# A change to a kernel

A Trainium2 kernel in Tile for eight cores. Each change is traced through the code before it is run; then its result is given, and at the end why.

## The inputs

From the reference program:

~~~python
kernel_name = 'mk_conv_preact_d4_conv_nchw256_r4_baff97'
~~~

The reference program's inputs, by name, type and shape, before any split over the cores:

~~~text
x: bfloat16 [32, 64, 28, 28]
L0_conv_fc1_w: bfloat16 [16, 64]
L0_conv_fc2_w: bfloat16 [256, 16]
L0_conv_fc2_b: bfloat16 [256]
L0_conv_weight: bfloat16 [4, 64, 64, 3, 3]
L1_conv_weight: bfloat16 [64, 64, 3, 3]
L1_conv_w_scale: bfloat16 [4]
L1_conv_ps_scale_p: bfloat16 [4]
L1_conv_ps_scale_n: bfloat16 [4]
L3_conv_w_proj: bfloat16 [192, 64]
L3_conv_b_proj: bfloat16 [192]
L3_conv_gn_w: bfloat16 [64]
L3_conv_gn_b: bfloat16 [64]
L3_conv_w_out: bfloat16 [64, 64]
L3_conv_b_out: bfloat16 [64]
~~~

## The kernel

This version passes the check below.

~~~python
import numpy as np
import ml_dtypes
import concourse.bass as bass
from concourse import mybir
from contextlib import ExitStack
F32 = mybir.dt.float32
BF = mybir.dt.bfloat16
FH = mybir.dt.float16
ALU = mybir.AluOpType
ACT = mybir.ActivationFunctionType
AX = mybir.AxisListType
NS = 4
HN = 392
MAGIC = 1536.0
ALPHA = 37.0 / 64.0
BETA = 56.0
AUG = BETA / (16 * ALPHA)
SUM_LO, SUM_HI = 1e-30, 1e34
def input_shard_spec():
    return {"x": (("core_a", "core_b", "hbm"), None, None, None)}
def _dct_const():
    n = 28
    v = np.arange(n)[:, None].astype(np.float64)
    j = np.arange(n)[None, :].astype(np.float64)
    f = np.cos(np.pi * (0.5 + j) * v / n) / np.sqrt(n) * np.where(v != 0, np.sqrt(2.0), 1.0)
    m = np.einsum("kh,vw->hwkv", f, f).reshape(784, 784)
    return np.ascontiguousarray(m.reshape(8, 98, 784).transpose(1, 0, 2)).astype(np.float16)
def _pack():
    p = np.arange(128)
    g = (p % 64) // 2
    parts = [("gm", (g[:, None] == g[None, :]) * 0.25, False), ("gmn", (g[:, None] == g[None, :]) * -0.25, False)]
    dgm = np.zeros((128, 64))
    dgm[p, p % 64] = np.where(p < 64, 1.0, -1.0)
    parts.append(("dgm", dgm, False))
    lo = (p % 32 < 16).astype(np.float64)
    cols = np.stack([np.where(p < 64, 1.0, -1.0), lo * 2 - 1, -ALPHA * (1 - lo), (p % 32 == 16) * 1.0, AUG * (1 - lo), 2 * AUG * (1 - lo), p < 64, p >= 64], 1)
    parts.append(("cols", cols, False))
    parts.append(("ident", np.eye(128), True))
    pm = np.zeros((128, 4, 128))
    for hf in range(2):
        for c in range(64):
            for t in range(2):
                pm[64 * hf + c, 2 * hf + t, 32 * (c // 16) + 16 * t + c % 16] = 1.0
    parts.append(("perm", pm.reshape(128, 512), True))
    parts.append(("id64", np.abs(dgm), True))
    vm = np.zeros((128, 4, 17))
    for h in range(4):
        vm[32 * h : 32 * h + 16, h] = 1.0
    parts.append(("vmask", vm.reshape(128, 68), True))
    off, where, blocks = 0, {}, []
    for name, a, is_bf in parts:
        if is_bf:
            w = np.ascontiguousarray(a.astype(ml_dtypes.bfloat16)).view(np.float32)
        else:
            w = a.astype(np.float32)
        where[name] = (off, w.shape[1], is_bf)
        blocks.append(w)
        off += w.shape[1]
    return np.ascontiguousarray(np.concatenate(blocks, 1)), where
def kernel(tc, ins, outs):
    nc = tc.nc
    out = outs[0]
    ins = {k: v[tuple(slice(None) for _ in v.shape)] for k, v in ins.items()}
    x = ins["x"]
    V, S, G, PE = nc.vector, nc.scalar, nc.gpsimd, nc.tensor
    pack_np, where = _pack()
    d_pack = nc.inline_tensor(pack_np, name="c_pack")
    d_dct = nc.inline_tensor(_dct_const(), name="c_dct")
    with ExitStack() as es:
        cp = es.enter_context(tc.tile_pool(name="cp", bufs=1))
        wp = es.enter_context(tc.tile_pool(name="wp", bufs=2))
        pp = es.enter_context(tc.tile_pool(name="pp", bufs=4))
        psS = es.enter_context(tc.tile_pool(name="psS", bufs=1, space=bass.MemoryType.PSUM))
        psP = es.enter_context(tc.tile_pool(name="psP", bufs=4, space=bass.MemoryType.PSUM))
        psO = es.enter_context(tc.tile_pool(name="psO", bufs=1, space=bass.MemoryType.PSUM))
        def ct(name, shape, dt=F32):
            return cp.tile(shape, dt, name=name)
        def pst(shape, dt=F32):
            return psP.tile(shape, dt, tag="pre", name="pre")
        xH = ct("xH", [128, NS, HN], BF)
        xD = ct("xD", [128, NS, 784], BF)
        xv = x.rearrange("s c h w -> c s (h w)")
        def ld_h(eng, a, b):
            if b == a + 1:
                eng.dma_start(out=xH[:, a], in_=xv[:, a].rearrange("c (f n) -> f c n", f=2))
            else:
                for f in range(2):
                    eng.dma_start(out=xH[64 * f : 64 * f + 64, a:b], in_=xv[:, a:b, f * HN : f * HN + HN])
        def ld_d(eng, a, b):
            if b == a + 1:
                eng.dma_start(out=xD[:, a], in_=xv[:, a].unsqueeze(0).to_broadcast([2, 64, 784]))
            else:
                for f in range(2):
                    eng.dma_start(out=xD[64 * f : 64 * f + 64, a:b], in_=xv[:, a:b])
        pack = ct("pack", [128, pack_np.shape[1]])
        w0n = ct("w0n", [128, 2, 576], BF)
        fc1n = ct("fc1n", [16, 2, 64], BF)
        fc2n = ct("fc2n", [128, 2, 16], BF)
        fc2T = ct("fc2T", [17, 256], BF)
        w1n = ct("w1n", [128, 576], BF)
        wn = ct("wn", [96, 2, 2, 64], BF)
        won = ct("won", [64, 2, 64], BF)
        rows = ct("rows", [1, 404], BF)
        dct = ct("dct", [98, 8, 784], FH)
        RO = {"b": (0, 192), "gw": (192, 64), "gb": (256, 64), "bo": (320, 64), "sw": (384, 4), "sp": (388, 4), "sn": (392, 4)}
        ld_h(nc.sync, 0, 1)
        nc.scalar.dma_start(out=pack[:], in_=d_pack[:, :])
        ld_d(nc.sync, 0, 1)
        nc.scalar.dma_start(out=fc1n[:], in_=ins["L0_conv_fc1_w"].unsqueeze(1).to_broadcast([16, 2, 64]))
        nc.sync.dma_start(out=fc2n[:], in_=ins["L0_conv_fc2_w"].rearrange("(k p) j -> p k j", p=128))
        nc.scalar.dma_start(out=w0n[:], in_=ins["L0_conv_weight"].rearrange("(kp k2) o i a b -> (k2 o) kp (i a b)", k2=2))
        nc.sync.dma_start(out=w1n[:], in_=ins["L1_conv_weight"].rearrange("o i a b -> o (i a b)").unsqueeze(0).to_broadcast([2, 64, 576]))
        nc.gpsimd.dma_start(out=fc2T[16:17, :], in_=ins["L0_conv_fc2_b"].unsqueeze(0))
        for nm, key in (("sw", "L1_conv_w_scale"), ("sp", "L1_conv_ps_scale_p"), ("sn", "L1_conv_ps_scale_n"), ("b", "L3_conv_b_proj"), ("gw", "L3_conv_gn_w"), ("gb", "L3_conv_gn_b"), ("bo", "L3_conv_b_out")):
            o, n = RO[nm]
            nc.gpsimd.dma_start(out=rows[:, o : o + n], in_=ins[key].unsqueeze(0))
        ld_h(nc.sync, 1, 2)
        ld_d(nc.sync, 1, 2)
        nc.sync.dma_start(out=dct[:], in_=d_dct[:, :, :])
        for b in range(2):
            nc.sync.dma_start(out=wn[:, b], in_=ins["L3_conv_w_proj"][96 * b : 96 * b + 96].unsqueeze(1).to_broadcast([96, 2, 64]))
        nc.sync.dma_start(out=won[:], in_=ins["L3_conv_w_out"].unsqueeze(1).to_broadcast([64, 2, 64]))
        ld_h(nc.sync, 2, 4)
        ld_d(nc.sync, 2, 4)
        def cview(name):
            o, n, is_bf = where[name]
            v = pack[:, o : o + n]
            return v.bitcast(BF) if is_bf else v
        gm, gmn, dgm, cols, ident, id64 = (cview(n) for n in ("gm", "gmn", "dgm", "cols", "ident", "id64"))
        perm = cview("perm").rearrange("p (k m) -> p k m", k=4)
        vmask = cview("vmask").rearrange("p (h d) -> p h d", h=4)
        sgn, sabs, kaug, vaug, qaug, qaug2 = (cols[:, i : i + 1] for i in range(6))
        k2mask = cols[:, 6:8]
        X0 = [ct(f"X0_{s}", [128, 30, 32], FH) for s in range(2)]
        X1 = [ct(f"X1_{s}", [128, 30, 32], FH) for s in range(2)]
        AG = [ct(f"AG_{s}", [128, 6, 64], FH) for s in range(2)]
        HB = [ct(f"HB_{s}", [17, 1], FH) for s in range(NS)]
        VT = [ct(f"VT_{s}", [128, 32], FH) for s in range(2)]
        kR = [ct(f"kR_{s}", [128, 128], FH) for s in range(NS)]
        kZ = [[ct(f"kZ_{s}_{h}", [128, 784], FH) for h in range(4)] for s in range(2)]
        PB = [ct(f"PB_{s}", [128, 768], BF) for s in range(4)]
        PT = [ct(f"PT_{s}", [128, 400 + 112], BF) for s in range(2)]
        epsv = ct("epsv", [1, 3])
        one1 = ct("one1", [1, 128])
        oneb = ct("oneb", [1, 128], BF)
        mhalf = ct("mhalf", [128, 1])
        magic_c = ct("magic_c", [128, 1])
        G.memset(mhalf[:], -0.5)
        V.memset(epsv[:], 0.0)
        V.memset(epsv[:, 1:2], 1e-5)
        V.memset(one1[:], 1.0)
        V.memset(oneb[:], 1.0)
        V.memset(magic_c[:], MAGIC)
        for s in range(NS):
            V.memset(HB[s][:], 1.0)
        for i in range(2):
            for b in (X0[i], X1[i]):
                V.memset(b[:, :, 0:2], 0.0)
                V.memset(b[:, :, 30:32], 0.0)
            V.memset(X0[i][:, 0:1], 0.0)
            V.memset(X0[i][:, 28:30], 0.0)
            V.memset(X1[i][:, 29:30], 0.0)
            V.memset(AG[i][64:128, 3:6], 0.0)
            V.memset(VT[i][:], 0.0)
            G.memset(PT[i][:, 400:512], 1.0)
        def zero_k():
            for s in range(NS):
                G.memset(kR[s][:].bitcast(F32), 0.0)
            yield
            for i in range(2):
                for h in range(4):
                    G.memset(kZ[i][h][:].bitcast(F32), 0.0)
                    yield
        fc1T = ct("fc1T", [128, 16], FH)
        fc2D = ct("fc2D", [17, 4, 2, 64], BF)
        W1 = ct("W1", [128, 6, 128], BF)
        sw32 = ct("sw32", [128, 12])
        sp32 = ct("sp32", [128, 4])
        sc1 = ct("sc1", [128, 4])
        DG = ct("DG", [128, 4, 64], BF)
        corr = ct("corr", [128, 1])
        WQ = ct("WQ", [128, 3, 4, 32], BF)
        brow = ct("brow", [1, 3, 4, 32], BF)
        bq = ct("bq", [128, 3])
        bq4 = ct("bq4", [128, 1])
        bvb = ct("bvb", [128, 4, 17], FH)
        WoT = ct("WoT", [128, 2, 64], BF)
        OT = [ct(f"OT_{s}", [128, 4, 128], BF) for s in range(2)]
        gwb = ct("gwb", [128, 4])
        def prep0():
            p = pst([128, 16], BF)
            PE.transpose(p[:], fc1n[:].rearrange("j d c -> j (d c)"), ident[0:16, 0:16])
            V.tensor_scalar(fc1T[:], p[:], 0.5, None, ALU.mult)
            p = pst([16, 2, 128], BF)
            for k in range(2):
                PE.transpose(p[:, k], fc2n[:, k], ident[:])
            V.tensor_copy(fc2T[0:16], p[:].rearrange("j k o -> j (k o)"))
            for k in range(4):
                V.tensor_copy(fc2D[:, k], fc2T[:, 64 * k : 64 * k + 64].unsqueeze(1).to_broadcast([17, 2, 64]))
        def prep1():
            p = pst([128, 12])
            PE.matmul(p[:], oneb[:], rows[:, 384:396], start=True, stop=True)
            V.tensor_copy(sw32[:], p[:])
            V.tensor_copy(sp32[0:64], sw32[0:64, 4:8])
            V.tensor_copy(sp32[64:128], sw32[64:128, 8:12])
            thr = ct("thr", [128, 3, 4])
            for i in range(3):
                V.tensor_scalar(thr[:, i], sw32[:, 0:4], 0.5 + i, None, ALU.mult)
            w1s = ct("w1s", [128, 4, 144], BF)
            V.tensor_scalar(w1s[:].rearrange("p g f -> p (g f)"), w1n[:], sgn, None, ALU.mult)
            wc = ct("wc", [128, 3, 4, 144], BF)
            for g in range(4):
                for i in range(3):
                    V.tensor_scalar(wc[:, i, g], w1s[:, g], thr[:, i, g : g + 1], None, ALU.is_ge if i == 1 else ALU.is_gt)
            yield
            V.tensor_tensor(wc[:, 0], wc[:, 0], wc[:, 1], ALU.add)
            wr = ct("wr", [128, 4, 144], BF)
            V.tensor_tensor(wr[:], wc[:, 0], wc[:, 2], ALU.add)
            w1q = ct("w1q", [128, 6, 4, 2, 16], BF)
            G.memset(w1q[:, 3:6, :, 1], 0.0)
            wr5 = wr[:].rearrange("p g (c a b) -> p b g c a", a=3, b=3)
            for t in range(3):
                for b in range(3):
                    V.tensor_copy(w1q[:, (0 if t < 2 else 3) + b, :, t % 2], wr5[:, b, :, :, t])
            yield
            for half in range(2):
                p = pst([128, 3, 128], BF)
                for i in range(3):
                    PE.transpose(p[:, i], w1q[:, 3 * half + i].rearrange("p g t c -> p (g t c)"), ident[:])
                S.copy(W1[:, 3 * half : 3 * half + 3], p[:])
            V.reciprocal(sc1[:], sp32[:])
            V.tensor_tensor(sc1[:], sw32[:, 0:4], sc1[:], ALU.mult)
            for g in range(4):
                V.tensor_scalar(DG[:, g], dgm, sp32[:, g : g + 1], None, ALU.mult)
            spd = ct("spd", [128, 4])
            V.tensor_tensor(spd[:], sw32[:, 8:12], sw32[:, 4:8], ALU.subtract)
            V.tensor_reduce(corr[:], spd[:], AX.X, ALU.add)
            V.tensor_scalar(corr[:], corr[:], MAGIC, None, ALU.mult)
        def prep3():
            p = pst([128, 2, 96], BF)
            for b in range(2):
                PE.transpose(p[:, b], wn[:, b].rearrange("r d c -> r (d c)"), ident[0:96, 0:96])
            V.memset(WQ[:, 1:3, :, 16:32], 0.0)
            pv = p[:].rearrange("p b (hh m d) -> p (b hh) m d", hh=2, m=3)
            V.tensor_copy(WQ[:, :, :, 0:16], pv.rearrange("p h m d -> p m h d"))
            V.tensor_copy(WQ[:, 0, :, 16:32], pv[:, :, 0])
            V.memset(brow[:], 0.0)
            rb = rows[:, 0:192].rearrange("o (h m d) -> o m h d", h=4, m=3)
            V.tensor_copy(brow[:, :, :, 0:16], rb)
            V.tensor_copy(brow[:, 0, :, 16:32], rb[:, 0])
            yield
            pb = pst([128, 6 + 68])
            for m in range(3):
                PE.matmul(pb[:, m : m + 1], brow[:, m].rearrange("o h d -> o (h d)"), oneb[:, 0:1], start=m == 0, stop=False, skip_group_check=True)
            for i, nm in enumerate(("gw", "gb", "bo")):
                o, n = RO[nm]
                PE.matmul(pb[:, 3 + i : 4 + i], dup[:, i], oneb[:, 0:1], start=False, stop=False, skip_group_check=True)
            PE.matmul(pb[:, 6:74], oneb[:], brow[:, 2, :, 0:17].rearrange("o h d -> o h d"), start=False, stop=True, skip_group_check=True)
            V.tensor_copy(bq[:], pb[:, 0:3])
            V.tensor_tensor(bq[:, 1:2], bq[:, 1:2], kaug, ALU.add)
            V.tensor_tensor(bq[:, 2:3], bq[:, 2:3], vaug, ALU.add)
            V.tensor_scalar(bq4[:], bq[:, 0:1], 4.0, qaug, ALU.mult, ALU.add)
            V.tensor_copy(gwb[:, 0:3], pb[:, 3:6])
            V.tensor_scalar(gwb[:, 3:4], pb[:, 5:6], 0.5, None, ALU.mult)
            V.memset(bvb[:], 1.0)
            V.tensor_copy(bvb[:, :, 0:16], pb[:, 6:74].rearrange("p (h d) -> p h d", d=17)[:, :, 0:16])
            p = pst([128, 64], BF)
            PE.transpose(p[:], won[:].rearrange("o d c -> o (d c)"), ident[0:64, 0:64])
            V.memset(WoT[:], 0.0)
            for k in range(2):
                V.tensor_copy(WoT[64 * k : 64 * k + 64, k], p[64 * k : 64 * k + 64])
                V.memset(OT[k][64:128, 3], 0.0)
        dup = ct("dup", [1, 3, 128], BF)
        def prep_dup():
            V.tensor_copy(dup[:].rearrange("o k (d c) -> o k d c", d=2), rows[:, 192:384].rearrange("o (k c) -> o k c", k=3).unsqueeze(2).to_broadcast([1, 3, 2, 64]))
        def stats(xin):
            st = wp.tile([128, 6], F32, name="st", bufs=4)
            V.bn_stats(st[:], xin)
            mv = wp.tile([128, 2], F32, name="mv", bufs=4)
            V.bn_aggr(mv[:], st[:])
            V.scalar_tensor_tensor(mv[:, 1:2], mv[:, 0:1], mv[:, 0:1], mv[:, 1:2], ALU.mult, ALU.add)
            yield
            pg = pst([128, 3])
            PE.matmul(pg[:], one1[:], epsv[:], start=True, stop=False, skip_group_check=True)
            PE.matmul(pg[:, 0:2], gm, mv[:], start=False, stop=False, skip_group_check=True)
            PE.matmul(pg[:, 2:3], gmn, mv[:, 0:1], start=False, stop=True, skip_group_check=True)
            g2 = pg
            var = wp.tile([128, 1], F32, name="var", bufs=4)
            V.tensor_scalar(var[:], g2[:, 0:1], g2[:, 2:3], g2[:, 1:2], ALU.mult, ALU.add)
            r = wp.tile([128, 1], F32, name="r", bufs=4)
            G.tensor_tensor(r[:], var[:], mhalf[:], ALU.pow)
            nm = wp.tile([128, 1], F32, name="nm", bufs=4)
            V.tensor_tensor(nm[:], g2[:, 2:3], r[:], ALU.mult)
            yield
            return r, nm, mv
        x1 = [ct(f"x1_{s}", [128, HN]) for s in range(NS)]
        x2 = [ct(f"x2_{s}", [128, HN]) for s in range(NS)]
        x3 = [ct(f"x3_{s}", [128, HN]) for s in range(NS)]
        y3 = [ct(f"y3_{s}", [128, HN]) for s in range(NS)]
        oH = ct("oH", [128, NS, HN], BF)
        okc = ct("okc", [128, NS])
        def stage0(s):
            X = X0[s % 2]
            r, nm, mv = yield from stats(xH[:, s])
            pl = wp.tile([128, 1], FH, name="pl")
            V.tensor_scalar(pl[:], mv[:, 0:1], r[:, 0:1], nm[:, 0:1], ALU.mult, ALU.add)
            ph = pst([16, 1])
            PE.matmul(ph[:], fc1T[:], pl[:], start=True, stop=True)
            V.tensor_scalar(HB[s][0:16], ph[:], 0.0, None, ALU.max)
            py = pst([128, 4])
            for i in range(4):
                PE.matmul(py[:, i : i + 1], fc2D[:, i].rearrange("j d o -> j (d o)"), HB[s][:], start=i == 0, stop=i == 3, skip_group_check=True)
            mx = wp.tile([128, 1], F32, name="mx")
            V.tensor_reduce(mx[:], py[:], AX.X, ALU.max)
            ey = wp.tile([128, 4], F32, name="ey")
            V.tensor_scalar(ey[:], py[:], mx[:, 0:1], None, ALU.subtract)
            S.activation(ey[:], ey[:], ACT.Exp, scale=0.25)
            xd = xD[:, s].rearrange("p (h w) -> p h w", w=28)
            V.tensor_scalar(X[0:64, 1:29, 2:30], xd[0:64], r[0:64, 0:1], nm[0:64, 0:1], ALU.mult, ALU.add)
            V.tensor_scalar(X[64:128, 0:28, 2:30], xd[64:128], r[64:128, 0:1], nm[64:128, 0:1], ALU.mult, ALU.add)
            yield
            sm = wp.tile([128, 1], F32, name="sm")
            V.tensor_reduce(sm[:], ey[:], AX.X, ALU.add)
            V.reciprocal(sm[:], sm[:])
            dg = wp.tile([128, 2, 64], FH, name="dg")
            eo = wp.tile([128, 2, 2], F32, name="eo")
            V.tensor_tensor(eo[:], ey[:].rearrange("p (a b) -> p a b", b=2), k2mask.unsqueeze(1).to_broadcast([128, 2, 2]), ALU.mult)
            V.tensor_reduce(ey[:, 0:2], eo[:], AX.X, ALU.add)
            for kp in range(2):
                V.tensor_scalar(dg[:, kp], id64, ey[:, kp : kp + 1], sm[:, 0:1], ALU.mult, ALU.mult)
            pa = pst([128, 6, 64])
            w0v = w0n[:].rearrange("p kp (i a) -> p kp i a", a=9)
            for t in range(2):
                for dx in range(3):
                    for kp in range(2):
                        PE.matmul(pa[64 * t : 64 * t + 64, dx], w0v[:, kp, :, 3 * t + dx], dg[:, kp], start=dx == 0 and kp == 0, stop=t == 1 and dx == 2 and kp == 1, skip_group_check=True)
            for dx in range(3):
                for kp in range(2):
                    PE.matmul(pa[0:64, 3 + dx], w0v[:, kp, :, 6 + dx], dg[:, kp], start=False, stop=dx == 2 and kp == 1, skip_group_check=True)
            ag = AG[s % 2]
            V.tensor_copy(ag[:, 0:3], pa[:, 0:3])
            (S.copy if s == 0 else V.tensor_copy)(ag[0:64, 3:6], pa[0:64, 3:6])
            yield
            pc = pst([128, HN])
            for sl in range(6):
                for hf in range(2):
                    r0 = 14 * hf + (2 if sl >= 3 else 0)
                    c0 = sl % 3 + 1
                    PE.matmul(pc[64 * hf : 64 * hf + 64], ag[:, sl], X[:, r0 : r0 + 14, c0 : c0 + 28], start=sl == 0, stop=sl == 5)
            V.tensor_tensor(x1[s][:], pc[:], xH[:, s], ALU.add)
            yield
        def stage1(s):
            X = X1[s % 2]
            r, nm, _ = yield from stats(x1[s][:])
            xp = wp.tile([128, 14, 28], FH, name="xp")
            V.tensor_scalar(xp[:], x1[s][:].rearrange("p (h w) -> p h w", w=28), r[:, 0:1], nm[:, 0:1], ALU.mult, ALU.add)
            pA = pst([128, 15, 28])
            PE.matmul(pA[:, 0:14], perm[:, 1], xp[:], start=True, stop=False, skip_group_check=True)
            PE.matmul(pA[:, 1:15], perm[:, 0], xp[:], start=False, stop=False, skip_group_check=True)
            PE.matmul(pA[:, 14:15], perm[:, 3], xp[:, 0:1], start=False, stop=True, skip_group_check=True)
            pB = pst([128, 14, 28])
            PE.matmul(pB[:], perm[:, 2], xp[:], start=True, stop=False, skip_group_check=True)
            PE.matmul(pB[:, 0:13], perm[:, 3], xp[:, 1:14], start=False, stop=True, skip_group_check=True)
            V.tensor_copy(X[:, 0:15, 2:30], pA[:])
            (S.copy if s < 2 else V.tensor_copy)(X[:, 15:29, 2:30], pB[:])
            yield
            qs = [wp.tile([128, 4, HN], FH, name="q", bufs=3) for _ in range(2)]
            items = [(hf, g) for hf in range(2) for g in range(4)]
            n_ev = 0
            for i0 in range(0, 8, 4):
                grp = items[i0 : i0 + 4]
                pcs = [pst([128, HN]) for _ in grp]
                for sl in range(6):
                    for (hf, g), pc in zip(grp, pcs):
                        r0 = 14 * hf + (2 if sl >= 3 else 0)
                        c0 = sl % 3 + 1
                        PE.matmul(pc[:], W1[32 * g : 32 * g + 32, sl], X[32 * g : 32 * g + 32, r0 : r0 + 14, c0 : c0 + 28], start=sl == 0, stop=sl == 5)
                for (hf, g), pc in zip(grp, pcs):
                    if n_ev % 2 and s < 2:
                        S.activation(qs[hf][:, g], pc[:], ACT.Identity, scale=sc1[:, g : g + 1], bias=magic_c[:, 0:1])
                    else:
                        V.tensor_scalar(qs[hf][:, g], pc[:], sc1[:, g : g + 1], MAGIC, ALU.mult, ALU.add)
                    n_ev += 1
                    if g == 3:
                        V.tensor_scalar(qs[hf][:], qs[hf][:], MAGIC + 127.0, MAGIC - 128.0, ALU.min, ALU.max)
                yield
            pq = pst([128, HN])
            for g in range(4):
                for hf in range(2):
                    PE.matmul(pq[64 * hf : 64 * hf + 64], DG[:, g], qs[hf][:, g], start=g == 0, stop=g == 3)
            V.scalar_tensor_tensor(x2[s][:], pq[:], corr[:, 0:1], x1[s][:], ALU.add, ALU.add)
            yield
        def stage2(s):
            xb = wp.tile([128, HN], BF, name="xb")
            (S.copy if s < 2 else G.tensor_copy)(xb[:], x2[s][:])
            pt = pst([98, 4, 128], BF)
            for b in range(4):
                PE.transpose(pt[:, b], xb[:, 98 * b : 98 * b + 98], ident[:])
            xT = wp.tile([98, 4, 128], BF, name="xT")
            (S.copy if s < 2 else V.tensor_copy)(xT[:], pt[:])
            yield
            r, nm, _ = yield from stats(x2[s][:])
            pd = pst([128, HN])
            for i in range(8):
                hf, b = divmod(i, 4)
                for ch in range(2):
                    PE.matmul(pd[64 * ch : 64 * ch + 64], xT[:, b, 64 * hf : 64 * hf + 64], dct[:, i, ch * HN : ch * HN + HN], start=i == 0, stop=i == 7)
            V.scalar_tensor_tensor(x3[s][:], pd[:], r[:, 0:1], x2[s][:], ALU.mult, ALU.add)
            V.scalar_tensor_tensor(x3[s][0:64, 0:1], nm[0:64], 28.0, x3[s][0:64, 0:1], ALU.mult, ALU.add)
            yield
        kT = [ct(f"kT_{s}", [128, 784], FH) for s in range(NS)]
        qA = [ct(f"qA_{s}", [128, 784], FH) for s in range(NS)]
        VV = [ct(f"VV_{s}", [128, 6, 4, 17], BF) for s in range(NS)]
        VR = [ct(f"VR_{s}", [128, 4, 17], BF) for s in range(NS)]
        def stage3(s):
            r, nm, _ = yield from stats(x3[s][:])
            a = wp.tile([128, 2], F32, name="a3")
            b = wp.tile([128, 1], F32, name="b3")
            V.tensor_tensor(a[:, 0:1], r[:], gwb[:, 0:1], ALU.mult)
            V.scalar_tensor_tensor(b[:], nm[:], gwb[:, 0:1], gwb[:, 1:2], ALU.mult, ALU.add)
            xn = wp.tile([128, HN], FH, name="xn3")
            V.tensor_scalar(xn[:], x3[s][:], a[:, 0:1], b[:, 0:1], ALU.mult, ALU.add)
            yield
            q0 = wp.tile([128, 784], FH, name="q0")
            for m in (1, 0):
                for hf in range(2):
                    p = pst([128, HN])
                    c = slice(hf * HN, hf * HN + HN)
                    PE.matmul(p[:], WQ[64 * hf : 64 * hf + 64, m].rearrange("p h d -> p (h d)"), xn[64 * hf : 64 * hf + 64], start=True, stop=True)
                    if m == 0:
                        if s == 0 and hf:
                            S.activation(q0[:, c], p[:], ACT.Identity, scale=4.0, bias=bq4[:, 0:1])
                        else:
                            V.tensor_scalar(q0[:, c], p[:], 4.0, bq4[:, 0:1], ALU.mult, ALU.add)
                    elif s == 0 and hf:
                        S.activation(kT[s][:, c], p[:], ACT.Identity, bias=bq[:, 1:2])
                    else:
                        V.tensor_scalar(kT[s][:, c], p[:], bq[:, 1:2], None, ALU.add)
                yield
            V.tensor_scalar(qA[s][:], q0[:], sabs, qaug2, ALU.mult, ALU.add)
            V.tensor_tensor(qA[s][:], qA[s][:], q0[:], ALU.max)
            for h in range(4):
                r = slice(32 * h, 32 * h + 32)
                (V if h % 2 == 0 else G).tensor_copy(kZ[s % 2][h][r], kT[s][r])
            yield
            pv = [pst([128, 3, 68]) for _ in range(2)]
            for j in range(3):
                for hf in range(2):
                    PE.matmul(pv[hf][:, j], xn[64 * hf : 64 * hf + 64, 128 * j : 128 * j + 128], WQ[64 * hf : 64 * hf + 64, 2, :, 0:17], start=j == 0, stop=j == 2, skip_group_check=True)
            for hf in range(2):
                V.tensor_tensor(VV[s][:, 3 * hf : 3 * hf + 3].rearrange("p j h d -> p j (h d)"), pv[hf][:], bvb[:].rearrange("p h d -> p (h d)").unsqueeze(1).to_broadcast([128, 3, 68]), ALU.add)
            yield
            vt = VT[s % 2]
            for hf in range(2):
                pr = pst([128, 8])
                PE.matmul(pr[:], WQ[64 * hf : 64 * hf + 64, 2].rearrange("p h d -> p (h d)"), xn[64 * hf : 64 * hf + 64, 384:392], start=True, stop=True)
                V.tensor_scalar(vt[:, 8 * hf : 8 * hf + 8], pr[:], bq[:, 2:3], None, ALU.add)
            vtt = wp.tile([128, 32], FH, name="vtt")
            V.transpose(vtt[:], vt[:])
            V.tensor_tensor(VR[s][:], vtt[:, 0:17].unsqueeze(1).to_broadcast([128, 4, 17]), vmask, ALU.mult)
            for h in range(4):
                G.tensor_copy(kR[s][32 * h : 32 * h + 32, 32 * h : 32 * h + 16].rearrange("p (f n) -> p f n", f=2), kT[s][32 * h : 32 * h + 32].rearrange("p (f n) -> p f n", f=2)[:, :, 384:392])
            yield
            G.tensor_scalar(a[:, 1:2], a[:, 0:1], 1.0, None, ALU.add)
            G.tensor_scalar(y3[s][:], x3[s][:], a[:, 1:2], b[:, 0:1], ALU.mult, ALU.add)
            yield
        S3 = psS.tile([128, 1536], F32, tag="S", name="S3")
        slot_n = [0]
        def attn(s):
            po = psO.tile([128, 7, 68], F32, tag="O", name="po")
            pt_ = PT[s % 2]
            vrem = VR[s][:].rearrange("p h d -> p (h d)")
            def sslot():
                o = 768 * (slot_n[0] % 2)
                slot_n[0] += 1
                return o
            def st(lhsT, o):
                for c0, c1 in ((0, 512), (512, 768)) if o == 0 else ((0, 256), (256, 768)):
                    PE.matmul(S3[:, o + c0 : o + c1], lhsT, qA[s][:, c0:c1], start=True, stop=True)
            def kcols(j):
                k0 = (j // 3) * HN + 128 * (j % 3)
                return slice(k0, k0 + 128)
            def av(pb, u):
                for it in range(6):
                    c = pb[:, 128 * it : 128 * it + 128]
                    if u is None:
                        PE.matmul(po[:, it], c, vrem, start=it == 0, stop=False, skip_group_check=True)
                    else:
                        h, j = u
                        PE.matmul(po[:, it, 17 * h : 17 * h + 17], c, VV[s][:, j, h], start=False, stop=False, skip_group_check=True)
            def av_tail():
                for n, (h, j) in enumerate(units[1:]):
                    PE.matmul(po[:, 6, 17 * h : 17 * h + 17], pt_[:, 16 * n : 16 * n + 128], VV[s][:, j, h], start=False, stop=n == 23, skip_group_check=True)
            units = [None] + [(h, j) for j in range(6) for h in range(4)]
            pend = []
            for n, u in enumerate(units):
                o = sslot()
                st(kR[s][:] if u is None else kZ[s % 2][u[0]][:, kcols(u[1])], o)
                pb = PB[slot_n[0] % 4]
                S.activation(pb[:], S3[:, o : o + 768], ACT.Exp)
                pend.append(lambda pb=pb, u=u: av(pb, u))
                if len(pend) > 1:
                    pend.pop(0)()
                if n == 3:
                    o = sslot()
                    for m, (h, j) in enumerate(units[1:]):
                        PE.matmul(S3[:, o + 16 * m : o + 16 * m + 16], kZ[s % 2][h][:, kcols(j)], qA[s][:, 768:784], start=True, stop=True, skip_group_check=True)
                    PE.matmul(S3[:, o + 384 : o + 400], kR[s][:], qA[s][:, 768:784], start=True, stop=True, skip_group_check=True)
                    S.activation(pt_[:, 0:400], S3[:, o : o + 400], ACT.Exp)
                    pend.append(lambda: (PE.matmul(po[:, 6], pt_[:, 384:512], vrem, start=False, stop=False, skip_group_check=True), av_tail()))
                yield
            for f in pend:
                f()
            pov = po[:].rearrange("p t (h d) -> p (t h) d", d=17)
            sums = wp.tile([128, 28], F32, name="sums")
            V.tensor_copy(sums[:], pov[:, :, 16])
            rs = wp.tile([128, 28], F32, name="rs")
            V.reciprocal(rs[:], sums[:])
            on = wp.tile([128, 28, 16], BF, name="on")
            V.tensor_tensor(on[:], pov[:, :, 0:16], rs[:].unsqueeze(2).to_broadcast([128, 28, 16]), ALU.mult)
            onv = on[:].rearrange("p th d -> p (th d)")
            yield
            pt = pst([128, 4, 128], BF)
            for i in range(4):
                n = 128 if i < 3 else 64
                PE.transpose(pt[0:n, i], onv[:, 128 * i : 128 * i + n], ident[:])
            oT = OT[s % 2]
            V.tensor_copy(oT[:, 0:3], pt[:, 0:3])
            V.tensor_copy(oT[0:64, 3, 0:16], pt[0:64, 3, 0:16])
            yield
            pw = pst([128, HN])
            pieces = [(0, 0, 128), (1, 128, 256), (2, 256, 384), (3, 384, 392), (3, 392, 512), (4, 512, 640), (5, 640, 768), (6, 768, 784)]
            seen = [False, False]
            for it, t0, t1 in pieces:
                par, hf = it % 2, t0 // HN
                PE.matmul(pw[64 * hf : 64 * hf + 64, t0 - HN * hf : t1 - HN * hf], WoT[:, par], oT[:, it // 2, t0 - 128 * it : t1 - 128 * it], start=not seen[hf], stop=t1 in (HN, 784), skip_group_check=True)
                seen[hf] = True
            th = wp.tile([128, HN], FH, name="th")
            S.activation(th[:], pw[:], ACT.Tanh, scale=0.5, bias=gwb[:, 3:4])
            zb = wp.tile([128, HN], F32, name="zb")
            V.tensor_scalar(zb[:], pw[:], gwb[:, 2:3], 0.5, ALU.add, ALU.mult)
            V.scalar_tensor_tensor(zb[:], th[:], 1.0, zb[:], ALU.add, ALU.mult)
            V.tensor_tensor(oH[:, s], zb[:], y3[s][:], ALU.add)
            t1_ = wp.tile([128, 28], F32, name="t1_")
            V.tensor_scalar(t1_[:], sums[:], SUM_LO, None, ALU.is_gt)
            V.scalar_tensor_tensor(t1_[:], sums[:], SUM_HI, t1_[:], ALU.is_lt, ALU.mult)
            V.tensor_reduce(okc[:, s : s + 1], t1_[:], AX.X, ALU.min)
            yield
        def chain(*gens):
            for g in gens:
                yield from g
        def run(g):
            for _ in g:
                pass
        def weave(*gens):
            gens = list(gens)
            while gens:
                for g in list(gens):
                    try:
                        next(g)
                    except StopIteration:
                        gens.remove(g)
        def prep_rest():
            prep_dup()
            yield
            yield from prep3()
        prep0()
        weave(stage0(0), prep1(), zero_k())
        weave(chain(stage1(0), stage2(0)), prep_rest(), stage0(1))
        weave(stage3(0), stage1(1))
        for s in range(NS):
            work = []
            if s + 1 < NS:
                work += [stage2(s + 1), stage3(s + 1)]
            if s + 2 < NS:
                work += [stage0(s + 2), stage1(s + 2)]
            weave(attn(s), chain(*work[:2]), chain(*work[2:]))
        every = ct("every", [128, 8, NS * HN], BF)
        with tc.collective(replica_groups=[list(range(8))], shared_outs=[every[:]], sems=1) as cc:
            (recv,) = cc.sems
            cc.remote_dma_broadcast_einops(every[:], oH[:].rearrange("p s n -> p (s n)"), remote_sem=recv, repeat="R p f -> S p R f")
            cc.wait_inc(recv, 16, acquire=[every[:]])
        ov = out.rearrange("b c h w -> c b (h w)")
        for r in range(0, 8, 2):
            for hf in range(2):
                nc.sync.dma_start(out=ov[:, 4 * r : 4 * r + 8, hf * HN : hf * HN + HN], in_=every[64 * hf : 64 * hf + 64, r : r + 2].rearrange("p r (s n) -> p (r s) n", s=NS))
~~~

## The check

Each version is built for the chip and then run in the instruction-level simulator with its race detector on. The run must end, and the outputs must be finite and agree with the reference within bounds. A version can fail by a data race, a semaphore race, a deadlock, NaN or inf, wrong values, a read of memory that it has not written, or a refusal by the build. The simulator fills memory that was never written with NaN and refuses most reads of bytes that still belong to an earlier tile. Tile gives a tile its slot at its first write; tiles of one tag take their slots in the order in which the code first writes them, while other ready work may be reordered; a deadlock over slots is found when the kernel is built. The race detector takes semaphore waits and drains, with what follows from them, as order. Queue order serves between TensorE's matmuls and transposes, except in the row-tile case below; on another engine it does not order a compute instruction's write after an earlier compute instruction's read, whatever the distance. It also counts as data races, when nothing orders them, two engines on one PSUM bank and 32-partition quadrant, reads included; two matmuls from different row tiles of one tiling mode into one bank and quadrant; and two Pool instructions in which different Q7 cores both read or both write the same 16 partitions, the cores being counted from each operand's start partition. A wait on an engine's compute instruction covers its earlier compute instructions. Most reads of SBUF or PSUM bytes last written under another tensor's name are refused, padding included.

## Change 1, to the kernel above

~~~diff
--- before.py
+++ after.py
@@ -70,8 +70,8 @@
         cp = es.enter_context(tc.tile_pool(name="cp", bufs=1))
         wp = es.enter_context(tc.tile_pool(name="wp", bufs=2))
         pp = es.enter_context(tc.tile_pool(name="pp", bufs=4))
-        psS = es.enter_context(tc.tile_pool(name="psS", bufs=1, space=bass.MemoryType.PSUM))
-        psP = es.enter_context(tc.tile_pool(name="psP", bufs=4, space=bass.MemoryType.PSUM))
+        psS = es.enter_context(tc.tile_pool(name="psS", bufs=2, space=bass.MemoryType.PSUM))
+        psP = es.enter_context(tc.tile_pool(name="psP", bufs=3, space=bass.MemoryType.PSUM))
         psO = es.enter_context(tc.tile_pool(name="psO", bufs=1, space=bass.MemoryType.PSUM))
         def ct(name, shape, dt=F32):
             return cp.tile(shape, dt, name=name)
@@ -138,8 +138,7 @@
         VT = [ct(f"VT_{s}", [128, 32], FH) for s in range(2)]
         kR = [ct(f"kR_{s}", [128, 128], FH) for s in range(NS)]
         kZ = [[ct(f"kZ_{s}_{h}", [128, 784], FH) for h in range(4)] for s in range(2)]
-        PB = [ct(f"PB_{s}", [128, 768], BF) for s in range(4)]
-        PT = [ct(f"PT_{s}", [128, 400 + 112], BF) for s in range(2)]
+        PB = [ct(f"PB_{s}", [128, 896], BF) for s in range(4)]
         epsv = ct("epsv", [1, 3])
         one1 = ct("one1", [1, 128])
         oneb = ct("oneb", [1, 128], BF)
@@ -162,7 +161,8 @@
             V.memset(X1[i][:, 29:30], 0.0)
             V.memset(AG[i][64:128, 3:6], 0.0)
             V.memset(VT[i][:], 0.0)
-            G.memset(PT[i][:, 400:512], 1.0)
+        for i in range(4):
+            G.memset(PB[i][:, 784:896].bitcast(F32), 1.0)
         def zero_k():
             for s in range(NS):
                 G.memset(kR[s][:].bitcast(F32), 0.0)
@@ -367,8 +367,8 @@
             qs = [wp.tile([128, 4, HN], FH, name="q", bufs=3) for _ in range(2)]
             items = [(hf, g) for hf in range(2) for g in range(4)]
             n_ev = 0
-            for i0 in range(0, 8, 4):
-                grp = items[i0 : i0 + 4]
+            for i0 in range(0, 8, 3):
+                grp = items[i0 : i0 + 3]
                 pcs = [pst([128, HN]) for _ in grp]
                 for sl in range(6):
                     for (hf, g), pc in zip(grp, pcs):
@@ -464,53 +464,36 @@
             G.tensor_scalar(a[:, 1:2], a[:, 0:1], 1.0, None, ALU.add)
             G.tensor_scalar(y3[s][:], x3[s][:], a[:, 1:2], b[:, 0:1], ALU.mult, ALU.add)
             yield
-        S3 = psS.tile([128, 1536], F32, tag="S", name="S3")
-        slot_n = [0]
+        unit_n = [0]
         def attn(s):
             po = psO.tile([128, 7, 68], F32, tag="O", name="po")
-            pt_ = PT[s % 2]
             vrem = VR[s][:].rearrange("p h d -> p (h d)")
-            def sslot():
-                o = 768 * (slot_n[0] % 2)
-                slot_n[0] += 1
-                return o
-            def st(lhsT, o):
-                for c0, c1 in ((0, 512), (512, 768)) if o == 0 else ((0, 256), (256, 768)):
-                    PE.matmul(S3[:, o + c0 : o + c1], lhsT, qA[s][:, c0:c1], start=True, stop=True)
             def kcols(j):
                 k0 = (j // 3) * HN + 128 * (j % 3)
                 return slice(k0, k0 + 128)
-            def av(pb, u):
-                for it in range(6):
+            def av(pb, u, last):
+                for it in range(7):
                     c = pb[:, 128 * it : 128 * it + 128]
                     if u is None:
                         PE.matmul(po[:, it], c, vrem, start=it == 0, stop=False, skip_group_check=True)
                     else:
                         h, j = u
-                        PE.matmul(po[:, it, 17 * h : 17 * h + 17], c, VV[s][:, j, h], start=False, stop=False, skip_group_check=True)
-            def av_tail():
-                for n, (h, j) in enumerate(units[1:]):
-                    PE.matmul(po[:, 6, 17 * h : 17 * h + 17], pt_[:, 16 * n : 16 * n + 128], VV[s][:, j, h], start=False, stop=n == 23, skip_group_check=True)
+                        PE.matmul(po[:, it, 17 * h : 17 * h + 17], c, VV[s][:, j, h], start=False, stop=last, skip_group_check=True)
             units = [None] + [(h, j) for j in range(6) for h in range(4)]
             pend = []
             for n, u in enumerate(units):
-                o = sslot()
-                st(kR[s][:] if u is None else kZ[s % 2][u[0]][:, kcols(u[1])], o)
-                pb = PB[slot_n[0] % 4]
-                S.activation(pb[:], S3[:, o : o + 768], ACT.Exp)
-                pend.append(lambda pb=pb, u=u: av(pb, u))
+                p = psS.tile([128, 1024], F32, tag="S", name="ps")
+                lhsT = kR[s][:] if u is None else kZ[s % 2][u[0]][:, kcols(u[1])]
+                for c0, c1 in ((0, 512), (512, 784)):
+                    PE.matmul(p[:, c0:c1], lhsT, qA[s][:, c0:c1], start=True, stop=True)
+                pb = PB[unit_n[0] % 4]
+                unit_n[0] += 1
+                S.activation(pb[:, 0:784], p[:, 0:784], ACT.Exp)
+                pend.append((pb, u, n == 24))
                 if len(pend) > 1:
-                    pend.pop(0)()
-                if n == 3:
-                    o = sslot()
-                    for m, (h, j) in enumerate(units[1:]):
-                        PE.matmul(S3[:, o + 16 * m : o + 16 * m + 16], kZ[s % 2][h][:, kcols(j)], qA[s][:, 768:784], start=True, stop=True, skip_group_check=True)
-                    PE.matmul(S3[:, o + 384 : o + 400], kR[s][:], qA[s][:, 768:784], start=True, stop=True, skip_group_check=True)
-                    S.activation(pt_[:, 0:400], S3[:, o : o + 400], ACT.Exp)
-                    pend.append(lambda: (PE.matmul(po[:, 6], pt_[:, 384:512], vrem, start=False, stop=False, skip_group_check=True), av_tail()))
+                    av(*pend.pop(0))
                 yield
-            for f in pend:
-                f()
+            av(*pend.pop(0))
             pov = po[:].rearrange("p t (h d) -> p (t h) d", d=17)
             sums = wp.tile([128, 28], F32, name="sums")
             V.tensor_copy(sums[:], pov[:, :, 16])
~~~

### Trace

1. The diff, hunk by hunk.
 - Pools: `psS` goes to `bufs=2`, `psP` to `bufs=3`; `psO` stays at 1.
 - `PB` grows to 896 bf16 columns in four buffers; `PT` goes.
 - The memset of `PT[i][:, 400:512]` is replaced by `G.memset(PB[i][:, 784:896].bitcast(F32), 1.0)` for four buffers.
 - `stage1` takes its eight (hf, g) items in groups of 3 instead of 4 on the `pre` tag.
 - `attn`: the fixed tile `S3` and `sslot` become a pool tile `p` of [128, 1024] per unit; scores are written as columns 0:512 and 512:784; Exp covers 784 columns; `av` runs `it` over 7; the tail block and `av_tail` go.

2. PSUM space. `p` is 1024 × 4 = 4096 B, two banks, times 2 slots = 4 banks. `psP` has 3 tiles of one bank. `po` is 7 × 68 × 4 = 1904 B, one bank. The sum is 8 of 8 banks, which fits. Each score matmul stays in one bank: columns 0:512 fill the first and 512:784 put 272 in the second, both within 512 fp32.

3. SBUF space. `PB` takes 4 × 1792 = 7168 B per partition. Before, `PB` took 4 × 1536 = 6144 and `PT` 2 × 1024 = 2048, together 8192. The total shrinks.

4. Can three `pre` slots deadlock? In code order, it is enough that the largest set live together is at most 3. `stage1` groups are items 0..2, 3..5 and 6..7; each group allocates at most three, accumulates, and evacuates all before its `yield`. `pA` and `pB` are two, evacuated before the yield. `pv` in `stage3` is two, read before the yield. `pg` in `stats` is last read by the `nm` line, before its yield. In `attn`, `pt` is copied before its yield, then `pw` is read by Tanh and the `zb` line in one step. No `pre` tile is held across a yield, so weaving adds no live tile, and 3 suffice.

5. Does grouping by 3 break the clamp? Item (0,3) is first in the second group; by then (0,0), (0,1), (0,2) were written in the first group, so `qs[0]` is complete when `if g == 3` clamps it. Item (1,3) is last of the third group, after (1,0), (1,1) and (1,2). The `n_ev` alternation only picks an engine. The `q` tag still has two tiles per call.

6. `psS` rotation. Trip n=0: `p` slot 0, Exp to `PB[0]`, `pend` length 1. Trip n=1: slot 1, `PB[1]`, then `av` of unit 0. Trip n=2: slot 0 again, after Exp 0 has read it; that dependency is between tiles of one tag and is tracked. Trip n=12: slot 0, `PB[0]`, whose readers were `av` of unit 8, issued at trip 9. Trip n=24: `PB[0]`, `last=True`; `av` of unit 23 runs, then the final `av(*pend.pop(0))` handles unit 24. `unit_n` continues at 25 for the next sample, so the next buffer is `PB[1]`. Nothing waits in a circle.

7. Accumulation in `po`. Unit 0 runs first with `start=it == 0`. The Trainium skill's PSUM page says that `first_mm` clears the bits of the whole bank over the written quadrants, and a later matmul without it overwrites where the bit is clear. All outputs span 128 partitions, so `it` 1..6 overwrite in unit 0 and later units add. The former tail for `it=6` is replaced by the same sequence; its first write is again the `vrem` one.

8. What feeds `it=6`? `c = pb[:, 768:896]`: columns 768:784 are Exp outputs, 784:896 only the memset. So output rows 0..15 of `po[:, 6]` are real queries and rows 16..127 depend on the memset alone. Bytes 1568..1791 are written before any read, under the name `PB`; byte 1568 is a multiple of 4, so the F32 view is legal, and nothing else writes there.

9. What does the memset write? The view is F32, 56 words, value 1.0, pattern 0x3F800000. As bf16 pairs, the low half is 0x0000 and the high half 0x3F80. So columns 784, 786, ..., 894 hold 0.0 and columns 785, 787, ..., 895 hold 1.0. The removed `G.memset(PT[i][:, 400:512], 1.0)` had no bitcast and put 1.0 in every element. The kernel's other bitcast memsets write 0.0, where the width does not matter.

10. Consequence for unit 0, `it=6`. Stationary column 16 (bf16 column 784) is 0.0 on all 128 partitions, so row 16 of `po[:, 6]` gets 0 for every one of 68 columns. The 24 later units use the same zero column, in all four `PB` buffers, and add 0. Rows 16, 18, ..., 126 end at exactly 0. Odd rows get the column sums of V, whose ones column is positive.

11. Is row 16 ever read? `V.tensor_copy(sums[:], pov[:, :, 16])` takes all 128 partitions and all 28 (t, h), so `sums[16, 24:28]` = 0. `V.reciprocal(rs[:], sums[:])` gives inf there. `V.tensor_tensor(on[:], pov[:, :, 0:16], rs..., ALU.mult)` forms 0 × inf = NaN, written to `on`. No clamp or mask stands between.

12. Does it stay in unused rows? `PE.transpose(pt[0:n, i], onv[:, 128 * i : ...], ident[:])` with i=3 takes columns 384:448, exactly tile 6. The Trainium skill's TensorE page describes a transpose as a matmul of the data with an identity, `in.T @ identity`; read as a sum, a NaN at partition 16 times 0 spoils queries 0..15 of tile 6, which go through `oT[0:64, 3, 0:16]` into `pw` and `oH`. If the transpose only moves data, the NaN lands in columns that are not copied. In either case inf and NaN have already arisen in `rs` and `on`.

13. Remaining places. `okc` would also become 0 for these rows, but no printed line sends it out. Exp reads `p` 0:784 over two banks, ordered after both matmuls. No leftover use of `PT`, `S3` or `slot_n` is printed.

14. Weighing. Space, slots, grouping and accumulation close. The bitcast memset leaves half the padding at 0.0, giving zero denominators in the first `attn`, on every schedule. The forecast is inf from `reciprocal`, then NaN in `on`, likely reaching the output through the transpose; the only escape is a check that ignores intermediates together with a pure-move transpose.

Verdict before the run: it produces NaN or inf (chance of passing: 7 in 100).

### Result

The version produced NaN or inf.

~~~text
concourse.bass_interp.WorkerFailure: Worker process crashed during simulation: 1 (exit code 1), 2 (exit code 1), 3 (exit code 1), 4 (exit code 1), 5 (exit code 1), 6 (exit code 1), 7 (exit code 1), 8 (exit code 1)
Worker 1 raised bass_rust.NonfiniteError: rs_1414 has 3584 nonfinite elements, 6.25%
(The other workers' errors are in this exception's `raised`, and on stderr.)
~~~

## Trying a fix

Steps 9 to 11 found it. Worker 1's `rs_1414` is `rs`: the even rows 16..126 of tile 6 are 56 rows × 4 heads = 224 infinities, 6.25% of 128 × 28 = 3584, the message's count. The padding must be 1.0 in every bf16 element.

~~~diff
--- before.py
+++ after.py
@@ -163,5 +163,5 @@
             V.memset(VT[i][:], 0.0)
         for i in range(4):
-            G.memset(PB[i][:, 784:896].bitcast(F32), 1.0)
+            G.memset(PB[i][:, 784:896], 1.0)
         def zero_k():
             for s in range(NS):
~~~

All 112 padding columns now hold 1.0, as the removed `PT` memset wrote them, so rows 16..127 of `po[:, 6]` sum positive ones-columns of V and `rs` and `on` stay finite. Sizes, slots and banks are unchanged: 8 of 8 PSUM banks, at most three live `pre` tiles. The remaining bitcast memsets write 0.0. What the first fault may have hidden is a race in the new rotation; the build already completed, so a slot deadlock is ruled out. Chance of passing: 93 in 100.

The patched version passed the check.

The run confirms the cure: with 1.0 in all 112 columns the check passes (not run on a chip). It adds no order and gives up nothing of the change. Two statements need correction. "the message's count": 3584 is the nonfinite count, which fits 224 infinities × 16 in the broadcast read, not the size of `rs`. "must be 1.0": another fill with finite, positive sums would serve.

## Why change 1 failed

A fill through a view writes the view's bit pattern, so a nonzero value survives a wider `bitcast` only if each narrow half encodes what is wanted. This follows from the dtypes. Before the change, `G.memset(PT[i][:, 400:512], 1.0)` wrote at bf16 width; the bitcast memsets of `kR` and `kZ` write 0.0, the same bits at either width.

The message's count belongs to the `on` line, which reads `rs` broadcast to [128, 28, 16]: 57344 elements, of which 224 × 16 are nonfinite.

The bad rows are padding queries, and the printed code does not settle the harm on a chip: if the transpose sums products with the identity, the NaN reaches `oH`; if it only moves data, the NaN stays in columns that are not copied.

The trace in hindsight. The forecast was right. Step 9 decided it, by splitting the fp32 1.0 into bf16 halves; steps 10 and 11 carried the zeros into `rs`, where the simulation stopped. The patched version, the same but for the memset, settles the doubts on three `pre` slots, grouping by 3 and the `psS` rotation. The NaN in `on` and its way through the transpose in step 12 were never reached; that step left both readings open.

To carry over. When a fill through a `bitcast` to a wider dtype has a nonzero value, write out the bits of each narrow element, and follow the padding to every reciprocal that reads it.
